# Self-attention row-maximum pass: the score tiles of the first four query blocks are handled two heads to a step

A Trainium2 kernel in raw Bass, reviewed for correctness before it was run.

## The reference

~~~python
import numpy as np
import jax
import jax.numpy as jnp
def _softmax(x, axis=-1):
    return jax.nn.softmax(x, axis=axis)
def _gelu(x):
    return jax.nn.gelu(x, approximate=True)
def _silu(x):
    return jax.nn.silu(x)
def _sigmoid(x):
    return jax.nn.sigmoid(x)
def _layernorm(x, axis=-1, eps=1e-05):
    m = jnp.mean(x, axis=axis, keepdims=True)
    v = jnp.var(x, axis=axis, keepdims=True)
    return (x - m) / jnp.sqrt(v + eps)
def _scatter_add(tgt, idx, src, axis=0):
    return tgt.at[idx].add(src)
def _segment_sum(src, seg, n):
    return jax.ops.segment_sum(src, seg, n)
kernel_name = 'mk_decoder_preln_d1_seqx_r4_fd1793'
def setup_inputs(seed: int=0):
    np.random.seed(seed)
    _w = jnp.asarray
    def _rec_inputs():
        import jax
        import jax.numpy as jnp
        _rk = jax.random.key(seed)
        x = -0.0002928 + 1 * jax.random.normal(jax.random.fold_in(_rk, 1), (4, 1024, 256), jnp.float32)
        _lenS = 1024 - jax.random.randint(jax.random.fold_in(_rk, 7), (4,), 0, max(1, 1024 // 4) + 1, jnp.int32)
        _lenS2 = 77 - jax.random.randint(jax.random.fold_in(_rk, 8), (4,), 0, max(1, 77 // 4) + 1, jnp.int32)
        _ctx_1024P = jax.random.normal(jax.random.fold_in(_rk, 11), (4, 16, 256), jnp.float32)
        _ctx_1024c = jax.random.dirichlet(jax.random.fold_in(_rk, 511), 0.3 * jnp.ones((16,), jnp.float32), (4, 77))
        _ctx_1024t = jnp.einsum('bsk,bkd->bsd', _ctx_1024c, _ctx_1024P)
        _ctx_1024t = _ctx_1024t * jax.lax.rsqrt(jnp.mean(jnp.square(_ctx_1024t)) + 1e-12) * 0.953939
        ctx_1024 = -1.39393e-06 + 0.999914 * (_ctx_1024t + 0.3 * jax.random.normal(jax.random.fold_in(_rk, 611), (4, 77, 256), jnp.float32))
        return (x, ctx_1024)
    x, ctx_1024 = _rec_inputs()
    def _L0_attn_setup():
        import jax, jax.numpy as jnp
        import numpy as np
        B, T, C = (2, 512, 256)
        H = 16
        D = C // H
        key = jax.random.key(seed)
        ks = jax.random.split(key, 9)
        s = 0.02
        return {'x': jax.random.normal(ks[0], (B, T, C), dtype=jnp.float32), 'Wq': jax.random.normal(ks[1], (C, C), dtype=jnp.float32) * s, 'bq': jnp.zeros((C,), dtype=jnp.float32), 'Wk': jax.random.normal(ks[2], (C, C), dtype=jnp.float32) * s, 'bk': jnp.zeros((C,), dtype=jnp.float32), 'Wv': jax.random.normal(ks[3], (C, C), dtype=jnp.float32) * s, 'bv': jnp.zeros((C,), dtype=jnp.float32), 'Wo': jax.random.normal(ks[4], (C, C), dtype=jnp.float32) * s, 'bo': jnp.zeros((C,), dtype=jnp.float32)}
    _L0_attn_all = _L0_attn_setup()
    _L0_attn_in = {k: v for k, v in _L0_attn_all.items() if k in ('Wq', 'bq', 'Wk', 'bk', 'Wv', 'bv', 'Wo', 'bo')}
    del _L0_attn_all
    def _L0_xattn_setup():
        import jax, jax.numpy as jnp
        import numpy as np
        import math
        B, S, D, H = (2, 512, 256, 16)
        DH = D // H
        def _split_heads(x):
            b, s, d = x.shape
            return x.reshape(b, s, H, DH).transpose(0, 2, 1, 3)
        key = jax.random.key(seed)
        ks = jax.random.split(key, 10)
        s = 1.0 / math.sqrt(D)
        return {'x_q': jax.random.normal(ks[0], (B, S, D), jnp.float32), 'x_kv': jax.random.normal(ks[1], (B, S, D), jnp.float32), 'W_q': jax.random.normal(ks[2], (D, D), jnp.float32) * s, 'b_q': jnp.zeros((D,), jnp.float32), 'W_k': jax.random.normal(ks[3], (D, D), jnp.float32) * s, 'b_k': jnp.zeros((D,), jnp.float32), 'W_v': jax.random.normal(ks[4], (D, D), jnp.float32) * s, 'b_v': jnp.zeros((D,), jnp.float32), 'W_out': jax.random.normal(ks[5], (D, D), jnp.float32) * s, 'b_out': jnp.zeros((D,), jnp.float32)}
    _L0_xattn_all = _L0_xattn_setup()
    _L0_xattn_in = {k: v for k, v in _L0_xattn_all.items() if k in ('W_q', 'b_q', 'W_k', 'b_k', 'W_v', 'b_v', 'W_out', 'b_out')}
    del _L0_xattn_all
    def _L0_ffn_setup():
        import jax, jax.numpy as jnp
        import numpy as np
        QMAX = 127.0
        def _ste_round(v):
            return v + jax.lax.stop_gradient(jnp.round(v) - v)
        def _act_fake_quant(x, clip_factor):
            scale = jax.nn.sigmoid(clip_factor) * jnp.max(jnp.abs(x)) / QMAX
            return jnp.clip(_ste_round(x / scale), -QMAX - 1.0, QMAX) * scale
        def _weight_fake_quant(w):
            scale = jnp.max(jnp.abs(w), axis=1, keepdims=True) / QMAX
            return jnp.clip(_ste_round(w / scale), -QMAX - 1.0, QMAX) * scale
        key = jax.random.key(seed)
        k1, k2, k3, k4 = jax.random.split(key, 4)
        B, S, H, I = (8, 2048, 256, 704)
        return {'x': jax.random.normal(k1, (B, S, H), dtype=jnp.float32), 'clip_x': jnp.full((1,), 4.0, dtype=jnp.float32), 'clip_down': jnp.full((1,), 4.0, dtype=jnp.float32), 'w_gate': jax.random.normal(k2, (I, H), dtype=jnp.float32) * 0.02, 'w_up': jax.random.normal(k3, (I, H), dtype=jnp.float32) * 0.02, 'w_down': jax.random.normal(k4, (H, I), dtype=jnp.float32) * 0.02}
    _L0_ffn_all = _L0_ffn_setup()
    _L0_ffn_in = {k: v for k, v in _L0_ffn_all.items() if k in ('clip_x', 'clip_down', 'w_gate', 'w_up', 'w_down')}
    del _L0_ffn_all
    return {'x': x, 'ctx_1024': ctx_1024, 'L0_attn_Wq': _L0_attn_in['Wq'], 'L0_attn_bq': _L0_attn_in['bq'], 'L0_attn_Wk': _L0_attn_in['Wk'], 'L0_attn_bk': _L0_attn_in['bk'], 'L0_attn_Wv': _L0_attn_in['Wv'], 'L0_attn_bv': _L0_attn_in['bv'], 'L0_attn_Wo': _L0_attn_in['Wo'], 'L0_attn_bo': _L0_attn_in['bo'], 'L0_xattn_W_q': _L0_xattn_in['W_q'], 'L0_xattn_b_q': _L0_xattn_in['b_q'], 'L0_xattn_W_k': _L0_xattn_in['W_k'], 'L0_xattn_b_k': _L0_xattn_in['b_k'], 'L0_xattn_W_v': _L0_xattn_in['W_v'], 'L0_xattn_b_v': _L0_xattn_in['b_v'], 'L0_xattn_W_out': _L0_xattn_in['W_out'], 'L0_xattn_b_out': _L0_xattn_in['b_out'], 'L0_ffn_clip_x': _L0_ffn_in['clip_x'], 'L0_ffn_clip_down': _L0_ffn_in['clip_down'], 'L0_ffn_w_gate': _L0_ffn_in['w_gate'], 'L0_ffn_w_up': _L0_ffn_in['w_up'], 'L0_ffn_w_down': _L0_ffn_in['w_down']}
def reference(x, ctx_1024, L0_attn_Wq, L0_attn_bq, L0_attn_Wk, L0_attn_bk, L0_attn_Wv, L0_attn_bv, L0_attn_Wo, L0_attn_bo, L0_xattn_W_q, L0_xattn_b_q, L0_xattn_W_k, L0_xattn_b_k, L0_xattn_W_v, L0_xattn_b_v, L0_xattn_W_out, L0_xattn_b_out, L0_ffn_clip_x, L0_ffn_clip_down, L0_ffn_w_gate, L0_ffn_w_up, L0_ffn_w_down):
    import jax
    import jax.numpy as jnp
    def _L0_attn_ref(x, Wq, bq, Wk, bk, Wv, bv, Wo, bo):
        import jax, jax.numpy as jnp
        import numpy as np
        B, T, C = (2, 512, 256)
        H = 16
        D = C // H
        b, t, c = x.shape
        scale = 1.0 / jnp.sqrt(jnp.asarray(D, dtype=x.dtype))
        def split_heads(y):
            return y.reshape(b, t, H, D).transpose(0, 2, 1, 3)
        q = split_heads(x @ Wq.T + bq)
        k = split_heads(x @ Wk.T + bk)
        v = split_heads(x @ Wv.T + bv)
        attn = jnp.einsum('bhqd,bhkd->bhqk', q, k) * scale
        causal = jnp.tril(jnp.ones((t, t), dtype=bool))
        attn = jnp.where(causal[None, None], attn, -jnp.inf)
        attn = jax.nn.softmax(attn, axis=-1)
        y = jnp.einsum('bhqk,bhkd->bhqd', attn, v)
        y = y.transpose(0, 2, 1, 3).reshape(b, t, c)
        return y @ Wo.T + bo
    def _L0_xattn_ref(x_q, x_kv, W_q, b_q, W_k, b_k, W_v, b_v, W_out, b_out):
        import jax, jax.numpy as jnp
        import numpy as np
        import math
        B, S, D, H = (2, 512, 256, 16)
        DH = D // H
        def _split_heads(x):
            b, s, d = x.shape
            return x.reshape(b, s, H, DH).transpose(0, 2, 1, 3)
        q = x_q @ W_q.T + b_q
        k = x_kv @ W_k.T + b_k
        v = x_kv @ W_v.T + b_v
        qh, kh, vh = (_split_heads(q), _split_heads(k), _split_heads(v))
        scale = 1.0 / math.sqrt(DH)
        logits = jnp.einsum('bhqd,bhkd->bhqk', qh, kh) * scale
        attn = jax.nn.softmax(logits, axis=-1)
        out = jnp.einsum('bhqk,bhkd->bhqd', attn, vh)
        out = out.transpose(0, 2, 1, 3).reshape(x_q.shape[0], x_q.shape[1], D)
        return out @ W_out.T + b_out
    def _L0_ffn_ref(x, clip_x, clip_down, w_gate, w_up, w_down):
        import jax, jax.numpy as jnp
        import numpy as np
        QMAX = 127.0
        def _ste_round(v):
            return v + jax.lax.stop_gradient(jnp.round(v) - v)
        def _act_fake_quant(x, clip_factor):
            scale = jax.nn.sigmoid(clip_factor) * jnp.max(jnp.abs(x)) / QMAX
            return jnp.clip(_ste_round(x / scale), -QMAX - 1.0, QMAX) * scale
        def _weight_fake_quant(w):
            scale = jnp.max(jnp.abs(w), axis=1, keepdims=True) / QMAX
            return jnp.clip(_ste_round(w / scale), -QMAX - 1.0, QMAX) * scale
        xq = _act_fake_quant(x, clip_x[0])
        gate = jnp.einsum('bsh,ih->bsi', xq, _weight_fake_quant(w_gate))
        up = jnp.einsum('bsh,ih->bsi', xq, _weight_fake_quant(w_up))
        h = _act_fake_quant(jax.nn.silu(gate) * up, clip_down[0])
        return jnp.einsum('bsi,hi->bsh', h, _weight_fake_quant(w_down))
    x = x + _L0_attn_ref(_layernorm(x, axis=-1), L0_attn_Wq, L0_attn_bq, L0_attn_Wk, L0_attn_bk, L0_attn_Wv, L0_attn_bv, L0_attn_Wo, L0_attn_bo)
    x = x + _L0_xattn_ref(_layernorm(x, axis=-1), ctx_1024, L0_xattn_W_q, L0_xattn_b_q, L0_xattn_W_k, L0_xattn_b_k, L0_xattn_W_v, L0_xattn_b_v, L0_xattn_W_out, L0_xattn_b_out)
    x = x + _L0_ffn_ref(_layernorm(x, axis=-1), L0_ffn_clip_x, L0_ffn_clip_down, L0_ffn_w_gate, L0_ffn_w_up, L0_ffn_w_down)
    return x
_drawn_inputs = setup_inputs
def setup_inputs(seed=0):
    import zlib
    import numpy as np
    out = dict(_drawn_inputs(seed))
    spreads = {'L0_attn_bq': (0.0, 0.8),
     'L0_attn_bk': (0.0, 0.8),
     'L0_attn_bv': (0.0, 0.29),
     'L0_attn_bo': (0.0, 0.1),
     'L0_xattn_b_q': (0.0, 0.39),
     'L0_xattn_b_k': (0.0, 0.8),
     'L0_xattn_b_v': (0.0, 0.1),
     'L0_xattn_b_out': (0.0, 0.1)}
    factors = {'L0_attn_Wq': 8.0, 'L0_attn_Wk': 8.0, 'L0_attn_Wv': 6.912}
    for name, (base, spread) in spreads.items():
        noise = np.random.default_rng([zlib.crc32(name.encode()), seed]).standard_normal(out[name].shape)
        drawn = base * np.exp(spread * noise) if base else spread * noise
        out[name] = jnp.asarray(drawn.astype(out[name].dtype))
    for name, factor in factors.items():
        out[name] = (out[name] * factor).astype(out[name].dtype)
    return out
~~~

## The kernel before

This version passed the check below.

Parts that the change does not touch are left out, as marked.

~~~python
from contextlib import ExitStack
import concourse.bass as bass
from concourse import mybir
ALU = mybir.AluOpType
ACT = mybir.ActivationFunctionType
AX = mybir.AxisListType
F32 = mybir.dt.float32
BF16 = mybir.dt.bfloat16
I32 = mybir.dt.int32
RMAX = bass.bass_isa.ReduceOp.max
P = 128
B, T, C = 4, 1024, 256
H, D = 16, 16
S = 77
F = 704
CC = C // P
TT = T // P
GH = 4
G = H // GH
HALF = 512
FT = -(-F // P)
FR = F - (FT - 1) * P
EPS = 1e-5
QMAX = 127.0
MAGIC = 12582912.0
RSQRT_SEED = 1597463007.0
SCALE = 0.25
Q_TERM = [0, 1, 2, 0, 1, 0]
K_TERM = [0, 0, 0, 1, 1, 2]
TERMS = len(Q_TERM)
ROWS = TERMS * D
SHIFT_ROWS = 2
VW = D + 1
UNITS = [(half, j) for half in range(2) for j in range(4 * (half + 1))]
NU = len(UNITS)
S1_TILES = [(i, h) for i in range(TT) for h in range(GH)]
LOOPS = B - 2
def unit_queries(half, j):
    return max(half * HALF, j * P), (half + 1) * HALF
def on_diagonal(u):
    return UNITS[u][1] >= 4 * UNITS[u][0]
def s1_plan(first, last):
    weight = [unit_queries(*UNITS[n // GH])[1] - unit_queries(*UNITS[n // GH])[0]
              if first <= n // GH <= last else 0 for n in range(NU * GH)]
    plan, at, cost = [], 0, [(i + 1) * P for i, _ in S1_TILES]
    for n in range(NU * GH):
        part = sum(weight[:n + 1]) / sum(weight)
        k = 0
        while at + k < len(cost) and sum(cost[:at + k]) + cost[at + k] / 2 <= part * sum(cost):
            k += 1
        plan.append(k)
        at += k
    assert at == len(cost)
    return plan
S1_PLAN = s1_plan(1, 8)
def attention_steps(prepare):
    steps = [(("s2", 0, 0, h), 0.2) for h in range(GH)] + [(("v", 0, n), 3.5) for n in range(2)]
    units = [(g, u) for g in range(G) for u in range(NU)]
    for at, (g, u) in enumerate(units):
        after = (g + 1) % G
        ahead = g + 1 < G or prepare
        n = sum(S1_PLAN[:u * GH])
        for h in range(GH):
            if at + 1 < len(units):
                steps.append((("s2",) + units[at + 1] + (h,), 0.2))
            if ahead:
                for _ in range(S1_PLAN[u * GH + h]):
                    steps.append((("s1", after, n), (S1_TILES[n][0] + 1) * 0.06))
                    n += 1
        if ahead and u == 8:
            steps += [(("mT", 0, after), 0.1), (("shift", 0, after), 0)]
        if u == 10 and (g + 2 < G or prepare):
            steps.append((("stack", 0, (g + 2) % G), 0))
        if u == 1 and g:
            steps.append((("yN", g - 1), 0.9))
        steps.append((("pv", g, u), 0.9))
        if u == 0 and g:
            steps.append((("keep", g - 1, 1), 0))
        if u == 4:
            steps.append((("keep", g, 0), 0))
    return steps + [(("keep", G - 1, 1), 0)]
GAP = {"cload": 0, "yN": 1, "yT": 1, "yT first": 3, "o": 1, "o first": 2, "stats": 1, "rstd": 1, "apply": 1, "xT": 1,
       "xT first": 3, "q": 2, "k": 2, "mid": 3, "xstack": 1, "bias": 0, "xs1": 1, "xs1 first": 7, "mT": 1, "shift": 0,
       "xs2": 1, "xs2 first": 2, "xy": 1, "xyN": 1, "rstore": 0, "tstore": 0, "xmax": 1, "xload": 1, "rload": 1,
       "stats first": 5, "kx": 2, "vx": 1, "midx": 2, "ckeep": 1, "cstore": 1}
SPANS = {"first": [(0.0, 0.35), (0.4, 0.68), (0.75, 0.95)], "body": [(0.0, 0.69), (0.75, 0.95)], "last": [(0.0, 0.9)]}
def between(steps, others):
    out, n = [], 0
    for at, s in enumerate(steps):
        out.append(s)
        while n < len(others) * (at + 1) // len(steps):
            out.append(others[n])
            n += 1
    return out
def spaced(steps):
    chain = []
    for s in steps:
        kind = {"ln": s[2] if s[0] == "ln" else "", "stack": "xstack"}.get(s[0], s[0])
        first = s in (("yT", 0, 0), ("yT", 1, 0), ("o", 0, 0), ("o", 1, 0), ("xT", 0, 0), ("xT", 1, 0), ("xT", 2, 0),
                      ("xs1", 0, 0), ("ln", 0, "stats", 0)) or (s[0] == "xs2" and s[2:] == (0, 0))
        chain.append((s, GAP[kind + " first" if first else kind]))
    return chain
def norm_steps(layer):
# ... lines 104 to 135 left out
RESIDUAL = [("rload",), ("bias", 0)]
# ... lines 137 to 152 left out
PHASES = {
# ... lines 154 to 194 left out
WIDE = Events(lambda s: s[0] in ("xT", "yT", "q", "k", "v", "o", "s1", "xs1", "mT", "yN", "xs2", "xy", "xyN", "kx", "vx"), 2)
NARROW = Events(one_of("s2"), 2)
PROBS = Events(one_of("pv"), 2)
PARTS = Events(lambda s: s[0] == "k" or s[0] == "q", 2)
MASKS = Events(lambda s: s[0] == "pv" and on_diagonal(s[2]))
KEEPS = Events(one_of("keep"))
MAXIMA = Events(one_of("mT"))
NORMS = Events(lambda s: s[0] == "ln" and s[2] == "apply")
BIASES = Events(one_of("bias"))
STACKS = [Events(lambda s, p=p: s[0] == "stack" and s[1] == 0 and s[2] % 2 == p) for p in range(2)]
XSTACKS = [Events(lambda s, p=p: s[0] == "stack" and s[1] == 1 and s[2] % 2 == p) for p in range(2)]
SHIFTS = [Events(lambda s, p=p: s[0] == "shift" and s[1] == 0 and s[2] % 2 == p) for p in range(2)]
XSHIFTS = [Events(lambda s, p=p: s[0] == "shift" and s[1] == 1 and s[2] % 2 == p) for p in range(2)]
XLOADS, RLOADS, CLOADS = Events(one_of("xload")), Events(one_of("rload")), Events(one_of("cload"))
XMAXES, RSTORES, TSTORES = Events(one_of("xmax")), Events(one_of("rstore")), Events(one_of("tstore"))
LINKS = {"stats": 1, "rstd": 15, "mT": 1, "yN": 1, "xyN": 1, "xmax": 2}
# ... lines 211 to 217 left out
def run_layers(nc, m, w):
    with ExitStack() as ctx:
        def sb(name, shape, dt=F32):
            return ctx.enter_context(nc.sbuf_tensor(name, shape, dt))
        def sem(name):
            return ctx.enter_context(nc.semaphore(name))
# ... lines 224 to 310 left out
        def _(sp):
# ... lines 312 to 314 left out
            def steps_of(at):
                batch = at.batch
                for s in at.steps():
# ... lines 318 to 394 left out
                    if s[0] == "tstore":
                        for c in range(CC):
                            wait(at, *freed(at, ("xT", 2, c)))
                        for half in range(2):
                            sp.dma_start(m.normT_hbm[bass.ds((batch - 1) * 2 + half, 1)].rearrange("f p c t -> p (f c) t"),
                                         xnT[:, :, half * HALF:half * HALF + HALF]).then_inc(t_stored, 16)
            run_phases(sp, steps_of)
            sp.wait_ge(r_stored, 32 * B)
            sp.wait_ge(t_stored, 32 * B)
        @block.gpsimd
        def _(pool):
            def constants():
# ... lines 407 to 418 left out
                pool.wait_ge(mask_done, 1)
                nc.gpsimd.memset(k_stack[ROWS:ROWS + SHIFT_ROWS, :, :, :], 1.0).then_inc(ones_done, 1)
                nc.gpsimd.memset(xk_stack[ROWS:ROWS + SHIFT_ROWS, :, :], 1.0).then_inc(ones_done, 1)
                pool.wait_ge(ones_done, 5)
                nc.gpsimd.memset(xprobs[:], 1.0).then_inc(ones_done, 1)
                pool.wait_ge(ones_done, 6)
            def steps_of(at):
                for s in at.steps():
# ... lines 427 to 439 left out
                    if s[0] == "bias":
# ... lines 441 to 446 left out
                        bias = m.bias_f[(1, 3)[s[1]]][:, :].unsqueeze(1).to_broadcast([P, TT, C])
                        nc.gpsimd.tensor_tensor(res[:], res[:], bias, ALU.add).then_inc(biased, 1)
                    if s[0] == "s2" and s[3] == GH - 1 and on_diagonal(s[2]):
                        unit = ("pv", s[1], s[2])
# ... lines 451 to 457 left out
        def _(act):
# ... lines 459 to 470 left out
            def steps_of(at):
                for s in at.steps():
# ... lines 473 to 489 left out
                    if s[0] in ("xT", "yT"):
# ... lines 491 to 495 left out
                        slot = WIDE.slot(at, s)
                        nc.scalar.activation(xnT[:, s[2], :], wide[slot], ACT.Copy).then_inc(wide_free[slot], 1)
                    if s[0] in ("q", "k"):
                        which, layer, c = s
# ... lines 500 to 520 left out
                    if s[0] == "mT":
                        slot = WIDE.slot(at, s)
                        act.wait_ge(wide_full, WIDE.upto(at, s))
                        nc.scalar.activation(max_rows[s[1]][:], wide[slot].bitcast(BF16)[0:2 * GH * TT, 0:P],
                                             ACT.Copy).then_inc(wide_free[slot], 1)
                    if s[0] == "s2":
                        _, g, u, h = s
# ... lines 528 to 531 left out
                        nc.scalar.activation(probs[PROBS.slot(at, unit)][:, h, 0:q1 - q0],
                                             narrow[NARROW.slot(at, s)][:, 0:q1 - q0], ACT.Exp,
                                             scale=SCALE).then_inc(exp_done, 1)
                    if s[0] == "xs2":
                        _, g, half, two = s
                        slot = WIDE.slot(at, s)
                        act.wait_ge(wide_full, WIDE.upto(at, s))
                        nc.scalar.activation(xprobs[:, 2 * two:2 * two + 2, :],
                                             wide[slot][0:S, :].rearrange("p (h n) -> p h n", h=2), ACT.Exp,
                                             scale=SCALE).then_inc(wide_free[slot], 1)
                    if s[0] == "keep":
                        _, g, half = s
# ... lines 544 to 550 left out
                    if s[0] == "xy":
# ... lines 552 to 554 left out
                        nc.scalar.activation(xy_sb[:, half * HALF:half * HALF + HALF], wide[slot][:, 0:HALF],
                                             ACT.Copy).then_inc(wide_free[slot], 1)
                if at.phase == "first":
                    act.wait_ge(ctx_kept, 16 * 2 * B)
            run_phases(act, steps_of)
        @block.tensor
        def _(pe):
# ... lines 562 to 580 left out
            def project_rows(at, name, weight):
                bank, n = wide_slot(at, name), name[-1]
                for t in range(4):
                    for a in range(CC):
                        last = nc.tensor.matmul(bank[:, C * t:C * t + C], xnT[:, a, P * (4 * n + t):P * (4 * n + t) + P],
                                                m.wT[:, weight, a, :], start=(a == 0 and t % 2 == 0), stop=(a == CC - 1),
                                                skip_group_check=True)
                last.then_inc(wide_full, 1)
            def steps_of(at):
# ... lines 590 to 594 left out
                for s in at.steps():
                    if s[0] == "kx":
                        bank, c = wide_slot(at, s), s[1]
                        for a in range(CC):
                            last = nc.tensor.matmul(bank[:, 0:B * S], m.wT[:, 5, a, P * c:P * c + P], ctxT[:, a, :],
                                                    start=(a == 0), stop=(a == CC - 1))
                        last.then_inc(wide_full, 1)
                    if s[0] == "vx":
                        bank, b = wide_slot(at, s), s[1]
                        for a in range(CC):
                            last = nc.tensor.matmul(bank[0:S, 0:C], ctxT[:, a, S * b:S * b + S], m.wT[:, 6, a, :],
                                                    start=(a == 0), stop=(a == CC - 1))
                        last.then_inc(wide_full, 1)
                    if s[0] == "wT":
# ... lines 609 to 612 left out
                        for i in range(FT):
                            rows = P if i < FT - 1 else FR
                            last = nc.tensor.transpose(bankb[4 + CC * n + c][:, P * i:P * i + rows],
                                                       gu_q[0:rows, n, i, P * c:P * c + P], m.identb[0:rows, 0:rows])
                        last.then_inc(f_turned, 1)
                    if s[0] == "wdT":
# ... lines 619 to 621 left out
                        for i in range(3 * n, 3 * n + 3):
                            rows = P if i < FT - 1 else FR
                            for o in range(CC):
                                last = nc.tensor.transpose(bankb[4 + n][0:rows, C * (i % 3) + P * o:C * (i % 3) + P * o + P],
                                                           d_q[:, o, P * i:P * i + rows], m.identb[:])
                        last.then_inc(f_turned, 1)
                    if s[0] == "wrow":
                        pe.wait_ge(diag_done, CC)
                        pe.wait_ge(f_kept, 3)
                        for o in range(CC):
                            last = nc.tensor.matmul(psum[:, 6, P * o:P * o + P], m.ones[:], diag[:, o, :], start=(o == 0),
                                                    stop=(o == CC - 1), skip_group_check=True)
                        last.then_inc(row_done, 1)
                    if s[0] == "xT":
                        pe.wait_ge(normed, NORMS.upto(at, ("ln", s[1], "apply", 3)))
                        turn_rows(at, s, xn)
                    if s[0] == "yT":
                        if s[2] == 0:
                            wait_freed(at, ("xyN" if s[1] else "yN", G - 1))
                        turn_rows(at, s, (y_nat, xn)[s[1]])
                    if s[0] in ("q", "k"):
                        if at.phase == "lead":
                            pe.wait_ge(qk_in, 16 * 2)
                        wait_freed(at, ("xT", s[1], CC - 1))
                        project_turned(at, s, 4 if s[1] else (0 if s[0] == "q" else 1))
                    if s[0] == "v":
                        project_rows(at, s, 2)
                    if s[0] == "o":
                        wait_freed(at, ("yT", s[1], CC - 1))
                        project_rows(at, s, (3, 7)[s[1]])
                    if s[0] == "s1":
                        _, g, n = s
                        (i, h), slot = S1_TILES[n], g % 2
                        if n == 0:
                            copied = STACKS[slot].before(at) if g == 1 else STACKS[slot].upto(at, ("stack", 0, g))
                            pe.wait_ge(stack_in[slot], 16 * 2 * TERMS * copied)
                        bank = wide_slot(at, s)
                        for k0 in range(0, (i + 1) * P, HALF):
                            k1 = min(k0 + HALF, (i + 1) * P)
                            last = nc.tensor.matmul(bank[:, k0:k1], q_stack[0:ROWS, slot, h, P * i:P * i + P],
                                                    k_stack[0:ROWS, slot, h, k0:k1], start=True, stop=True)
                        last.then_inc(wide_full, 1)
                    if s[0] == "xs1":
                        _, g, n = s
                        slot = g % 2
                        if n == 0:
                            pe.wait_ge(xstack_in[slot], 16 * TERMS * XSTACKS[slot].upto(at, ("stack", 1, g)))
                            pe.wait_ge(ctx_in, 32 * CLOADS.upto(at, ("cload",)))
                        bank = wide_slot(at, s)
                        for a in range(2):
                            i = 2 * n + a
                            for h in range(GH):
                                last = nc.tensor.matmul(bank[:, HALF * a + S * h:HALF * a + S * h + S],
                                                        xq_stack[0:ROWS, slot, h, P * i:P * i + P],
                                                        xk_now[0:ROWS, GH * g + h, :],
                                                        start=(h == 0), stop=(h == GH - 1), skip_group_check=True)
                        last.then_inc(wide_full, 1)
                    if s[0] == "mT":
                        bank = wide_slot(at, s).bitcast(BF16)
                        pe.wait_ge(max_split, MAXIMA.upto(at, s))
                        apart(pe, at)
                        nc.tensor.transpose(bank[0:2 * GH * TT, 0:P], negmax[s[1]][:].rearrange("p a h i -> p (a h i)"),
                                            m.identb[:]).then_inc(wide_full, 1)
                    if s[0] == "s2":
                        _, g, u, h = s
                        (half, j), slot = UNITS[u], g % 2
                        q0, q1 = unit_queries(half, j)
                        if (u, h) == (0, 0):
                            shifts = SHIFTS[slot]
                            pe.wait_ge(max_in[slot], 16 * (shifts.upto(at, ("shift", 0, g)) if g else shifts.before(at)))
                        until(pe, exp_done, NARROW.place(at, s) - 1)
                        nc.tensor.matmul(narrow[NARROW.slot(at, s)][:, 0:q1 - q0], k_stack[:, slot, h, P * j:P * j + P],
                                         q_stack[:, slot, h, q0:q1], start=True, stop=True).then_inc(narrow_full, 1)
                    if s[0] == "xs2":
                        _, g, half, two = s
                        slot = g % 2
                        if (half, two) == (0, 0):
                            pe.wait_ge(xmax_in[slot], 16 * XSHIFTS[slot].upto(at, ("shift", 1, g)))
                        bank = wide_slot(at, s)
                        for n in range(2):
                            h = 2 * two + n
                            last = nc.tensor.matmul(bank[0:S, HALF * n:HALF * n + HALF], xk_now[:, GH * g + h, :],
                                                    xq_stack[:, slot, h, half * HALF:half * HALF + HALF],
                                                    start=True, stop=True)
                        last.then_inc(wide_full, 1)
                    if s[0] == "pv":
# ... lines 708 to 718 left out
                        for h in range(GH):
                            last = nc.tensor.matmul(psum[32 * h:32 * h + VW, 6 + half, q0 - half * HALF:q1 - half * HALF],
                                                    v_sb[:, j, GH * g + h, :], probs[slot][:, h, 0:q1 - q0],
                                                    start=(j == 0), stop=(j == 4 * half + 3))
                        last.then_inc(multiplied, 1)
                    if s[0] == "xy":
                        _, g, half = s
                        wait_freed(at, ("xs2", g, half, 1))
                        bank = wide_slot(at, s)
                        for h in range(GH):
                            last = nc.tensor.matmul(bank[32 * h:32 * h + 32, 0:HALF], xv_now[:, GH * g + h, :],
# ... lines 730 to 743 left out
        def _(dve):
            def steps_of(at):
# ... lines 746 to 793 left out
                for s in at.steps():
                    if s[0] == "kx":
                        c, slot = s[1], WIDE.slot(at, s)
                        dve.wait_ge(xhi, c + 1)
                        until(dve, xlow, c)
                        nc.vector.scalar_tensor_tensor(out=xk_rem, in0=wide[slot][:, 0:B * S],
                                                       scalar=m.bias_t[:, 3, c:c + 1], in1=xk_parts[c][0],
                                                       op0=ALU.add, op1=ALU.subtract).then_inc(wide_free[slot], 1)
                        dve.wait_ge(*freed(at, s))
                        nc.vector.tensor_copy(xk_parts[c][1], xk_rem).then_inc(xmid, 1)
                    if s[0] == "vx":
                        b, slot = s[1], WIDE.slot(at, s)
                        dve.wait_ge(wide_full, WIDE.upto(at, s))
                        nc.vector.tensor_tensor(xv_all[:, b, :, 0:D], wide[slot][0:S, 0:C].rearrange("p (h d) -> p h d", d=D),
                                                m.bias_f[2][0:S, :].rearrange("p (h d) -> p h d", d=D),
                                                ALU.add).then_inc(wide_free[slot], 1)
                    if s[0] == "wq":
                        _, n, i = s
# ... lines 812 to 814 left out
                        if i in (0, FT - 1):
                            i1 = FT - 1 if i == 0 else FT
                            wlink(nc.vector.tensor_reduce(m.wscale[0:rows, n, i:i1], gu_nat[0:rows, n, i:i1, :], AX.X,
                                                          ALU.max, apply_absolute_value=True))
                            wlink(nc.vector.tensor_scalar(m.wscale[0:rows, n, i:i1], m.wscale[0:rows, n, i:i1],
                                                          1.0 / QMAX, None, ALU.mult))
                            wlink(nc.vector.reciprocal(winv[0:rows, n, i:i1], m.wscale[0:rows, n, i:i1]))
                        wlink(nc.vector.tensor_scalar(gu_nat[0:rows, n, i, :], gu_nat[0:rows, n, i, :],
                                                      winv[0:rows, n, i:i + 1], MAGIC, ALU.mult, ALU.add))
                        last = nc.vector.tensor_scalar(gu_q[0:rows, n, i, :], gu_nat[0:rows, n, i, :], -MAGIC, None, ALU.add)
                        if i == FT - 1:
                            last.then_inc(quantized, 1)
                    if s[0] == "wd":
                        o = s[1]
                        if o == 0:
                            wlink(nc.vector.tensor_reduce(dscale[:], d_nat, AX.X, ALU.max, apply_absolute_value=True))
                            wlink(nc.vector.tensor_scalar(dscale[:], dscale[:], 1.0 / QMAX, None, ALU.mult))
                            wlink(nc.vector.reciprocal(dinv[:], dscale[:]))
                        wlink(nc.vector.tensor_scalar(d_nat[:, o, :], d_nat[:, o, :], dinv[:, o:o + 1], MAGIC,
                                                      ALU.mult, ALU.add))
                        last = nc.vector.tensor_scalar(d_q[:, o, :], d_nat[:, o, :], -MAGIC, None, ALU.add)
                        if o == CC - 1:
                            last.then_inc(quantized, 1)
                    if s[0] == "wrow":
                        for o in range(CC):
                            nc.vector.tensor_scalar(diag[:, o, :], m.ident[:], dscale[:, o:o + 1], None,
                                                    ALU.mult).then_inc(diag_done, 1)
                        dve.wait_ge(row_done, 1)
                        nc.vector.tensor_copy(m.dscale_f[:], psum[:, 6, 0:C])
                    if s[0] == "ln":
                        layernorm(s)
                    if s[0] in ("q", "k"):
                        which, layer, c = s
                        n, slot = (2 if layer else (0 if which == "q" else 1)), WIDE.slot(at, s)
                        parts = xq_parts if layer else (q_parts, k_parts)[n][:, c]
                        if at.phase == "lead":
                            dve.wait_ge(small_in, 16 * 7)
                        dve.wait_ge(hi_done, PARTS.upto(at, s))
                        until(dve, low_done, PARTS.place(at, s) - 1)
                        nc.vector.scalar_tensor_tensor(out=rem[PARTS.slot(at, s)][:], in0=wide[slot],
                                                       scalar=m.bias_t[:, n, c:c + 1], in1=parts[:, 0, :],
                                                       op0=ALU.add, op1=ALU.subtract).then_inc(wide_free[slot], 1)
                    if s[0] == "v":
                        n, slot = s[2], WIDE.slot(at, s)
                        dve.wait_ge(wide_full, WIDE.upto(at, s))
                        bias = m.bias_f[0][:, :].rearrange("p (h d) -> p h d", d=D).unsqueeze(1).to_broadcast([P, 4, H, D])
                        nc.vector.tensor_tensor(v_sb[:, 4 * n:4 * n + 4, :, 0:D],
                                                wide[slot].rearrange("p (t h d) -> p t h d", t=4, d=D), bias,
                                                ALU.add).then_inc(wide_free[slot], 1)
                    if s[0] == "s1":
                        (i, h), slot = S1_TILES[s[2]], WIDE.slot(at, s)
                        if at.phase == "lead":
                            dve.wait_ge(mask_done, 1)
                        w_ = (i + 1) * P
                        dve.wait_ge(wide_full, WIDE.upto(at, s))
                        apart(dve, at)
                        nc.vector.tensor_tensor_reduce(out=junk[slot][:, 0:w_], in0=wide[slot][:, 0:w_],
                                                       in1=m.mask[:, T - w_:T], scale=1.0, scalar=-3e38,
                                                       op0=ALU.add, op1=ALU.max,
                                                       accum_out=rowmax[0][:, h, i:i + 1]).then_inc(wide_free[slot], 1)
                    if s[0] == "xs1":
                        n, slot = s[2], WIDE.slot(at, s)
                        dve.wait_ge(wide_full, WIDE.upto(at, s))
                        nc.vector.tensor_reduce(
                            rowmax[1][:, :, 2 * n:2 * n + 2].rearrange("p h i -> p i h"),
                            wide[slot].rearrange("p (a n) -> p a n", a=2)[:, :, 0:GH * S].rearrange(
                                "p a (h s) -> p a h s", s=S), AX.X, ALU.max).then_inc(wide_free[slot], 1)
                    if s[0] == "mT":
                        layer, g = s[1:]
                        dve.wait_ge(*freed(at, ("xs1", g, TT // 2 - 1) if layer else ("s1", g, len(S1_TILES) - 1)))
                        link(nc.vector.tensor_scalar(negmax[layer][:, 0, :, :], rowmax[layer][:], -1.0, None, ALU.mult))
                        nc.vector.scalar_tensor_tensor(out=negmax[layer][:, 1, :, :], in0=rowmax[layer][:], scalar=-1.0,
                                                       in1=negmax[layer][:, 0, :, :],
                                                       op0=ALU.mult, op1=ALU.subtract).then_inc(max_split, 1)
                    if s[0] in ("yN", "xyN"):
                        layer, g, slot = int(s[0] == "xyN"), s[1], WIDE.slot(at, s)
                        bank = wide[slot].rearrange("p (t h d) -> p t h d", h=GH, d=2 * D)
                        dve.wait_ge(wide_full, WIDE.upto(at, s))
                        link(nc.vector.reciprocal(rsum[layer][:], bank[:, :, :, D]))
                        nc.vector.tensor_tensor(
                            (y_nat, xn)[layer][:, :, GH * D * g:GH * D * g + GH * D].rearrange("p t (h d) -> p t h d", d=D),
                            bank[:, :, :, 0:D], rsum[layer][:].unsqueeze(3).to_broadcast([P, TT, GH, D]),
                            ALU.mult).then_inc(wide_free[slot], 1)
                    if s[0] == "o":
                        layer, n, slot = s[1], s[2], WIDE.slot(at, s)
                        biases = BIASES.upto(at, ("bias", 1)) if layer else BIASES.before(at)
                        dve.wait_ge(biased, biases)
                        dve.wait_ge(wide_full, WIDE.upto(at, s))
                        rows = res[:, 4 * n:4 * n + 4, :]
                        nc.vector.tensor_tensor(rows, wide[slot].rearrange("p (t c) -> p t c", t=4), rows,
                                                ALU.add).then_inc(wide_free[slot], 1)
                    if s[0] == "xmax":
                        dve.wait_ge(normed, NORMS.upto(at, ("ln", 2, "apply", 3)))
                        link(nc.vector.tensor_reduce(bmax[:], xn[:], AX.XY, ALU.max, apply_absolute_value=True))
                        link(nc.vector.tensor_tensor(m.xmax[:], m.xmax[:], bmax[:], ALU.max))
                        nc.vector.memset(bmax[:], 0.0).then_inc(xmax_done, 1)
                assert count[0] == links, (at.phase, count, links)
            run_phases(dve, steps_of)
def feed_forward(nc, m, w, out):
    NB = B * T // HALF
    with ExitStack() as ctx:
        def sb(name, shape, dt=F32):
            return ctx.enter_context(nc.sbuf_tensor(name, shape, dt))
        def sem(name):
            return ctx.enter_context(nc.semaphore(name))
        def pair(name):
            return [sem(f"{name}{s}") for s in range(2)]
        hidden = sb("hidden", [P, NB, FT, HALF])
        xf = [sb(f"xf{s}", [P, CC, HALF]) for s in range(2)]
        xr = [sb(f"xr{s}", [P, CC, HALF]) for s in range(2)]
        xq = [sb(f"xq{s}", [P, CC, HALF], BF16) for s in range(2)]
        silu = [sb(f"silu{s}", [P, HALF]) for s in range(4)]
        hmax = sb("hmax", [P, NB * FT])
        small = sb("small", [P, 16])
        gscale, uscale = sb("gscale", [P, FT]), sb("uscale", [P, FT])
        dscale = sb("dscale2", [P, C])
        magic = sb("magic", [P, 1])
        hr = [sb(f"hr{s}", [P, HALF]) for s in range(4)]
        hq = [sb(f"hq{s}", [P, FT, HALF], BF16) for s in range(2)]
        resid = [sb(f"resid{s}", [P, 4, C]) for s in range(2)]
        o_sb = [sb(f"o_sb{s}", [P, 4, C]) for s in range(2)]
        psum = m.psum
        EXPC, SIG, XALL, XSC, XINV, HLOC, HALL, HSC, HINV, TMP = (slice(n, n + 1) for n in (0, 2, 4, 5, 6, 7, 8, 9, 10, 11))
        EXPC, SIG = slice(0, 2), slice(2, 4)
# ... lines 939 to 947 left out
        PAIRS = 2 * FT
# ... lines 949 to 964 left out
        def _(pool):
# ... lines 966 to 969 left out
            with pool.Fori(0, NB // 2) as k:
                for s in range(2):
                    pool.wait_ge(resid_in[s], k * 16 + 16)
                    pool.wait_ge(o_scaled[s], k + 1)
                    nc.gpsimd.tensor_tensor(o_sb[s][:], o_sb[s][:], resid[s][:], ALU.add).then_inc(o_done[s], 1)
        @block.scalar
        def _(act):
            nc.scalar.activation(small[:, EXPC], m.clips[:], ACT.Exp, scale=-1.0).then_inc(clip_exp, 1)
            act.wait_ge(scaled, 1)
            act.wait_ge(prep, 1)
            with act.Fori(0, NB // 2) as k:
# ... lines 981 to 986 left out
                for s in range(2):
                    for i in range(FT):
                        rows, n = (P if i < FT - 1 else FR), s * FT + i
                        act.wait_ge(gu_full, k * PAIRS + n + 1)
                        nc.scalar.activation(silu[n % 4][0:rows, :], psum[0:rows, 2 * (n % 4), :], ACT.Silu,
                                             scale=gscale[0:rows, i:i + 1]).then_inc(silu_done, 1)
            act.wait_ge(scaled, 3)
            with act.Fori(0, NB // 2) as k:
# ... lines 995 to 1025 left out
        def _(dve):
# ... lines 1027 to 1051 left out
            with dve.Fori(0, NB // 2) as k:
                def clip_x(s):
                    dve.wait_ge(rounded[s], k + 2)
                    nc.vector.tensor_scalar(xq[s][:], xr[s][:], -MAGIC, QMAX, ALU.add, ALU.min).then_inc(xtmp, 1)
                    dve.wait_ge(xtmp, k * 2 + s + 1)
                    nc.vector.tensor_scalar(xq[s][:], xq[s][:], -QMAX - 1.0, None, ALU.max).then_inc(clipped[s], 1)
                clip_x(0)
                clip_x(1)
                for s in range(2):
                    for i in range(FT):
# ... lines 1062 to 1068 left out
                        nc.vector.tensor_reduce(hmax[0:rows, bass.ds(k * PAIRS + n, 1)], here, AX.X, ALU.max,
                                                apply_absolute_value=True).then_inc(max_step, 1)
            dve.wait_ge(max_step, NB * FT)
            nc.vector.tensor_reduce(small[:, HLOC], hmax[:], AX.X, ALU.max).then_inc(scaled, 1)
            dve.wait_ge(reduced, 2)
            link(nc.vector.tensor_tensor(small[:, HSC], small[:, 3:4], small[:, HALL], ALU.mult))
# ... lines 1075 to 1078 left out
            with dve.Fori(0, NB // 2) as k:
                for s in range(2):
                    for i in range(FT):
                        rows, n = (P if i < FT - 1 else FR), s * FT + i
                        dve.wait_ge(hr_done, k * PAIRS + n + 1)
                        nc.vector.tensor_scalar(hq[s][0:rows, i, :], hr[n % 4][0:rows, :], -MAGIC, QMAX,
                                                ALU.add, ALU.min).then_inc(hr_free, 1)
                    dve.wait_ge(hr_free, k * PAIRS + s * FT + FT + 4)
                    nc.vector.tensor_scalar(hq[s][:, 0:FT - 1, :], hq[s][:, 0:FT - 1, :], -QMAX - 1.0, None, ALU.max)
                    nc.vector.tensor_scalar(hq[s][0:FR, FT - 1, :], hq[s][0:FR, FT - 1, :], -QMAX - 1.0, None,
                                            ALU.max).then_inc(hq_done[s], 1)
                for s in range(2):
                    dve.wait_ge(down_done[s], k + 2)
# ... lines 1092 to 1096 left out
def decoder_layer(nc, w, out):
    m = Shared()
    with ExitStack() as whole:
        def keep(name, shape, dt=F32):
            return whole.enter_context(nc.sbuf_tensor(name, shape, dt))
# ... lines 1102 to 1111 left out
        m.psum = whole.enter_context(nc.psum_tensor("psum", [P, 8, HALF], F32))
        m.xk_hbm = nc.dram_tensor("xk_hbm", (B, ROWS + SHIFT_ROWS, H, S), BF16).ap()
        m.xv_hbm = nc.dram_tensor("xv_hbm", (B, S, H, 2 * D), F32).ap()
        m.resid_hbm = nc.dram_tensor("resid_hbm", (2 * B, P, TT // 2, C), F32).ap()
        m.normT_hbm = nc.dram_tensor("normT_hbm", (2 * B, P, CC, HALF), F32).ap()
        with ExitStack() as layers:
            def part(name, shape, dt=F32):
                return layers.enter_context(nc.sbuf_tensor(name, shape, dt))
# ... lines 1120 to 1127 left out
def kernel(**inputs):
# ... lines 1129 to 1156 left out
    for name, a in data.items():
        arrays[f"in_{name}"] = _np.ascontiguousarray(a)
        w[name] = nc.dram_tensor(f"in_{name}", a.shape, F32, kind="ExternalInput").ap()
    y = nc.dram_tensor("out_0", (B, T, C), F32, kind="ExternalOutput").ap()
# ... lines 1161 to 1164 left out
~~~

## The change

The pass that finds each query row's maximum score uses a two-bank PSUM slot per step, yet for query blocks 0 to 3 the scores of one head fill at most one bank. The change puts two heads in one step for those blocks, the first in the slot's lower bank and the second in its upper bank. This cuts the steps per head group from 32 to 24 and saves semaphore handshakes between the tensor and vector engines. Blocks 4 to 7 keep one head per step, and the interleaving plan weighs each step by its number of heads so that the schedule keeps its shape.

~~~diff
--- before.py
+++ after.py
@@ -32,18 +32,19 @@
 SHIFT_ROWS = 2
 VW = D + 1
 UNITS = [(half, j) for half in range(2) for j in range(4 * (half + 1))]
 NU = len(UNITS)
-S1_TILES = [(i, h) for i in range(TT) for h in range(GH)]
+S1_TILES = [(i, (h, h + 1)) for i in range(TT // 2) for h in (0, 2)] + \
+           [(i, (h,)) for i in range(TT // 2, TT) for h in range(GH)]
 LOOPS = B - 2
 def unit_queries(half, j):
     return max(half * HALF, j * P), (half + 1) * HALF
 def on_diagonal(u):
     return UNITS[u][1] >= 4 * UNITS[u][0]
 def s1_plan(first, last):
     weight = [unit_queries(*UNITS[n // GH])[1] - unit_queries(*UNITS[n // GH])[0]
               if first <= n // GH <= last else 0 for n in range(NU * GH)]
-    plan, at, cost = [], 0, [(i + 1) * P for i, _ in S1_TILES]
+    plan, at, cost = [], 0, [(i + 1) * P * len(heads) for i, heads in S1_TILES]
     for n in range(NU * GH):
         part = sum(weight[:n + 1]) / sum(weight)
         k = 0
         while at + k < len(cost) and sum(cost[:at + k]) + cost[at + k] / 2 <= part * sum(cost):
@@ -64,9 +65,9 @@
             if at + 1 < len(units):
                 steps.append((("s2",) + units[at + 1] + (h,), 0.2))
             if ahead:
                 for _ in range(S1_PLAN[u * GH + h]):
-                    steps.append((("s1", after, n), (S1_TILES[n][0] + 1) * 0.06))
+                    steps.append((("s1", after, n), (S1_TILES[n][0] + 1) * len(S1_TILES[n][1]) * 0.06))
                     n += 1
         if ahead and u == 8:
             steps += [(("mT", 0, after), 0.1), (("shift", 0, after), 0)]
         if u == 10 and (g + 2 < G or prepare):
@@ -650,17 +651,19 @@
                         wait_freed(at, ("yT", s[1], CC - 1))
                         project_rows(at, s, (3, 7)[s[1]])
                     if s[0] == "s1":
                         _, g, n = s
-                        (i, h), slot = S1_TILES[n], g % 2
+                        (i, heads), slot = S1_TILES[n], g % 2
                         if n == 0:
                             copied = STACKS[slot].before(at) if g == 1 else STACKS[slot].upto(at, ("stack", 0, g))
                             pe.wait_ge(stack_in[slot], 16 * 2 * TERMS * copied)
                         bank = wide_slot(at, s)
-                        for k0 in range(0, (i + 1) * P, HALF):
-                            k1 = min(k0 + HALF, (i + 1) * P)
-                            last = nc.tensor.matmul(bank[:, k0:k1], q_stack[0:ROWS, slot, h, P * i:P * i + P],
-                                                    k_stack[0:ROWS, slot, h, k0:k1], start=True, stop=True)
+                        for n, h in enumerate(heads):
+                            for k0 in range(0, (i + 1) * P, HALF):
+                                k1 = min(k0 + HALF, (i + 1) * P)
+                                last = nc.tensor.matmul(bank[:, HALF * n + k0:HALF * n + k1],
+                                                        q_stack[0:ROWS, slot, h, P * i:P * i + P],
+                                                        k_stack[0:ROWS, slot, h, k0:k1], start=True, stop=True)
                         last.then_inc(wide_full, 1)
                     if s[0] == "xs1":
                         _, g, n = s
                         slot = g % 2
@@ -861,18 +864,20 @@
                         nc.vector.tensor_tensor(v_sb[:, 4 * n:4 * n + 4, :, 0:D],
                                                 wide[slot].rearrange("p (t h d) -> p t h d", t=4, d=D), bias,
                                                 ALU.add).then_inc(wide_free[slot], 1)
                     if s[0] == "s1":
-                        (i, h), slot = S1_TILES[s[2]], WIDE.slot(at, s)
+                        (i, heads), slot = S1_TILES[s[2]], WIDE.slot(at, s)
                         if at.phase == "lead":
                             dve.wait_ge(mask_done, 1)
-                        w_ = (i + 1) * P
                         dve.wait_ge(wide_full, WIDE.upto(at, s))
                         apart(dve, at)
-                        nc.vector.tensor_tensor_reduce(out=junk[slot][:, 0:w_], in0=wide[slot][:, 0:w_],
-                                                       in1=m.mask[:, T - w_:T], scale=1.0, scalar=-3e38,
-                                                       op0=ALU.add, op1=ALU.max,
-                                                       accum_out=rowmax[0][:, h, i:i + 1]).then_inc(wide_free[slot], 1)
+                        for n, h in enumerate(heads):
+                            keys = slice(HALF * n, HALF * n + (i + 1) * P)
+                            last = nc.vector.tensor_tensor_reduce(out=junk[slot][:, keys], in0=wide[slot][:, keys],
+                                                                  in1=m.mask[:, T - (i + 1) * P:T], scale=1.0,
+                                                                  scalar=-3e38, op0=ALU.add, op1=ALU.max,
+                                                                  accum_out=rowmax[0][:, h, i:i + 1])
+                        last.then_inc(wide_free[slot], 1)
                     if s[0] == "xs1":
                         n, slot = s[2], WIDE.slot(at, s)
                         dve.wait_ge(wide_full, WIDE.upto(at, s))
                         nc.vector.tensor_reduce(
~~~

## The check

The check is the build for the chip, then a run in the instruction-level simulator with its race detector on. The run must end, and the outputs must be finite and agree with the reference within bounds. The ways it can end:

A. it passes
B. a data race: two accesses to the same memory (SBUF, PSUM or DRAM) that nothing orders, a PSUM bank conflict among them
C. a semaphore race: a wait that different increments can meet, or an increment or clear that is not ordered with a wait and can change what the wait sees
D. deadlock or hang: instructions wait on each other for ever, whether the build finds the cycle, the simulator stops, or the run times out
E. NaN or inf turns up in an output or on the way
F. wrong values: finite, but they differ from the reference by more than the check allows
G. a read of memory that was never written or still holds another tile's data, or an access out of bounds
H. the build refuses the kernel: no space, an operand or instruction that the hardware rules do not allow, or a check of the builder such as low-precision accumulation
I. the chip stops the program with an error

## The review, before the run

**Coverage.** `S1_TILES` now has 4·2 = 8 pair entries and 4·4 = 16 single entries, 24 in all. The heads in the pairs are (0,1) and (2,3), so each (i, h) of the 8×4 grid appears once and every element `rowmax[0][:, h, i:i+1]` is written once per group.

**PSUM layout.** `wide[slot]` spans 1024 fp32 columns, two banks; the old tile i=7 used all of them. A pair has i ≤ 3, so a head needs at most 512 columns and `range(0, (i + 1) * P, HALF)` gives one matmul. Head 1 goes to `HALF * n + k0`, from 512 to at most 1024, inside the second bank. A single has n = 0 and two matmuls, as before. No matmul crosses a bank. Two `start=True` groups never meet in one bank within a step, so the zero-region rule on the Trainium skill's PSUM page is not touched.

**Reader.** `keys = slice(HALF * n, HALF * n + (i + 1) * P)` names exactly the columns written, so nothing unwritten is read. The mask slice has the same width, (i+1)·128, and ends at T, so its triangle falls on the diagonal block for both heads. `junk[slot]` already took 1024 columns, and the two ranges in a pair are disjoint.

**Handshake.** Each step still gives one `wide_full` and one `wide_free[slot]`, both on the last instruction. PE matmuls complete in order, so `wide_full` covers both heads.

On DVE the first reduction has no increment of its own and rests on the second's. The passing version already relies on that order. The `hq` clamp increments `hq_done` only on its second instruction. In `mT`, the wait on the last `s1` step also had to cover the preceding step in the other slot.

Neither reduction in a pair reads or writes what the other writes, so no wait is needed between them. Reuse of `junk[slot]` two wide steps later is ordered through `wide_free`, PE and `wide_full`.

**`rowmax` across groups.** `mT` waits on `len(S1_TILES) - 1`, which follows the new length. The next group's writes come after PE's `max_split` wait and a later `wide_full`, as before.

**Slot parity.** A group loses 8 wide steps, a full batch 32. Both are even, so the two-slot rotation in the loop body keeps its parity. Counts come from `WIDE.upto` over the same step list on every engine.

**Plan.** Costs still sum to 128·4·36 = 18432. At n = 35 (unit 8, last head) `part` is exactly 1.0, so all 24 tiles are placed before the `mT` at u == 8 and the assertion holds. The step weight times `len(...)` sums to 8.64 per group as before. Cumulative cost at the `stack` steps (u == 10) is unchanged, so side chains placed by cost keep their places to within about one tile.

**Shadowed `n`.** Both inner loops rebind `n`. On PE the `if n == 0` stack wait and `wide_slot(at, s)` come earlier; on DVE `s[2]` is read earlier. Nothing later in either branch uses the old value.

**Numerics and rules.** Each maximum has the same operands, operations and seed. There is one PSUM input and one SBUF input, all from partition 0.

**Least trust.** The code not shown deserves it. A hard-coded 32, or a lead phase that enumerates tiles otherwise than by `S1_TILES`, would give an index error at build or a missing step. `between(steps, others)` places by index. `apart(dve, at)` is now called once for two reductions. Its arguments name only the engine and the position, which suggests that one call is enough for both.

Chances: A 0.85, B 0.05, C 0.01, D 0.02, E 0.01, F 0.02, G 0.01, H 0.03, I 0.00

Forecast: A

## The result

The version passed the check.

## Which parts matter

Each of these was run through the same check:

- the change without its part at lines 865 to 874 (from `(i, h), slot = S1_TILES[s[2]], WIDE.slot(at, s)`) of the kernel before: was refused by the build ("ValueError: Slice must be None, int, slice, DynSlice, or RuntimeValue /   line 746, in run_layers: @block.vector /   line 915, in _: run_phases(dve, steps_of)")

## Why

**Every printed reader of an entry was changed with it.** An entry of `S1_TILES` now holds a tuple of heads. The printed users are `s1_plan`, `attention_steps`, the `s1` branches of the tensor and vector engines, and `len(S1_TILES) - 1` in `mT`. The run without lines 865 to 874 shows what one missed reader costs. The old unpacking makes `h` a tuple, and the only place in that branch that indexes with it is `rowmax[0][:, h, i:i + 1]`. The build refused with "Slice must be None, int, slice, DynSlice, or RuntimeValue". That run tests only the type of the index; it says nothing about banks or ordering.

**Bank layout.** A slot holds 1024 fp32 columns, two banks of 512. Pairs exist only for i ≤ 3, where a head needs (i + 1)·128 ≤ 512 columns. `HALF * n + k0` therefore gives head 0 the first bank and head 1 the second. Packing by (i + 1)·P instead would put the second head of i = 2 at columns 384 to 767, across a bank border (not run). Pairing i = 4 would place head 1, from column 512, over head 0's columns 512 to 639 and past the slot's 1024 columns (not run).

**Reader against writer.** `keys = slice(HALF * n, HALF * n + (i + 1) * P)` names the columns just written. The mask `m.mask[:, T - (i + 1) * P:T]` has the same width and depends only on i, so both heads of a pair share it rightly.

**One increment per step.** On the tensor engine `last.then_inc(wide_full, 1)` stands outside both loops, and on the vector engine `last.then_inc(wide_free[slot], 1)` stands outside the head loop. The `WIDE` events count steps, so one increment each keeps the waits right. Indenting either into its head loop would count a pair twice, and later waits on that semaphore could pass early (not run).

**First reduction of a pair.** It carries no increment, so the slot's release rests on the vector engine finishing it before the second. The race detector accepted this.

**`rowmax` into `mT`.** `mT` waits on the last `s1` step, which is still the single tile i = 7, h = 3. The index follows the new length of 24. Both groupings cover the 32 (i, h) cells once.

**Rotation and plan.** A group of `s1` steps shrinks from 32 to 24 and a batch from 128 to 96, so the parity of the two-slot rotation does not change. Costs still sum to 5120 + 13312 = 18432. `part` reaches 1.0 at n = 35, unit 8, so every tile stands before `mT`. The key `s1` is absent from `LINKS`, and `assert count[0] == links` held with fewer steps.

**Rebound `n`.** The tensor engine's `if n == 0` wait on `stack_in` comes before `for n, h in enumerate(heads)`. Were that test moved below the loop, n would be 1 after the pair that opens each group, and that step would skip the wait for the stacks (not run).

**Not settled.** The bodies of `Events`, `apart` and the phase tables are not printed; the pass shows only that they tolerate the new count. No timing is shown, so the gain from fewer handshakes is unproven.

## On a chip

The pass does not show on silicon that the second reduction's increment implies that the first has finished reading its bank. The Trainium skill's PSUM page calls the VectorE queue strict FIFO and says that an increment attached to an engine instruction fires on its completion, which supports the scheme, though the page does not say outright that VectorE instructions finish in order. No chip run is shown.

## The review in hindsight

The forecast of A was right. What decided it was the layout step, which bounded a paired head at 512 columns and put the second at 512 so that no matmul crosses a bank, together with the count of one `wide_full` and one `wide_free[slot]` per step. The parity argument, 8 steps fewer per group and 32 per batch, closed the rotation question as far as the printed code allows.

The review also looked at the rebound `n` and found that its last use as a tile number precedes the loops. It placed least trust in code that is not printed, and named an index error at build as one form a missed user of the table would take. The run with the vector part left out also failed at build, but on the type of an index, a tuple, and not on a hard-coded count or an unprinted user.

One thin spot: it never lists the printed users of `S1_TILES` one by one, though that list is the check that run bears on. The remark that side chains keep their places "to within about one tile" is an estimate, and nothing shown measures it.

## What to carry to other kernels

When a work table's entry changes shape, find every place that unpacks it and check producer and consumer together; here, leaving the consumer's old unpacking in place was enough for the build to refuse the kernel. When two pieces of work share one PSUM slot, keep each matmul's output inside one PSUM bank of 512 fp32 columns. Then check that each semaphore still gets one increment per counted step, on an instruction whose completion implies that the rest of the step is complete, and that the step count keeps its parity over a two-slot rotation.
